# A change to a kernel

A Trainium2 kernel in raw Bass. Each change is traced through the code before it is run; then its result is given, and at the end why.

## The inputs

From the reference program:

~~~python
kernel_name = 'mk_xattn_ffn_d1_seqx_r2_e5b600'
~~~

The reference program's inputs, by name, type and shape:

~~~text
x: float32 [16, 224, 512]
ctx_768: float32 [16, 750, 384]
mask_BxS2_bk0: bool [16, 750]
L0_xattn_W_q: float32 [512, 512]
L0_xattn_W_k: float32 [384, 512]
L0_xattn_W_v: float32 [384, 512]
L0_xattn_W_o: float32 [512, 512]
L0_xattn_b_o: float32 [512]
L0_ffn_Wr: float32 [512, 8]
L0_ffn_W1: float32 [8, 512, 2048]
L0_ffn_W2: float32 [8, 2048, 512]
~~~

## The kernel

This version passes the check below. Parts that the changes do not touch are left out, as marked.

~~~python
from contextlib import ExitStack
import concourse.bass as bass
from concourse import mybir
F32 = mybir.dt.float32
F32R = mybir.dt.float32r
I32 = mybir.dt.int32
U32 = mybir.dt.uint32
U8 = mybir.dt.uint8
ALU = mybir.AluOpType
ACT = mybir.ActivationFunctionType
AX = mybir.AxisListType
B, S, D = 16, 224, 512
SK, DC = 750, 384
# ... lines 14 to 19 left out
KC = 125
NKEY = 2 * KC
DCH, CCH = D // 128, DC // 128
# ... lines 23 to 28 left out
CAPT = (CAP + 127) // 128
BLK = 3
# ... lines 31 to 34 left out
def f32(ap):
    return ap.bitcast(F32)
def wait_unless_first(engine, sem, value):
    if not isinstance(value, int) or value > 0:
        engine.wait_ge(sem, value)
def held(engine, passed, sem, value):
    engine.wait_ge(sem, value)
    engine.sem_inc(passed, 1)
def preamble(nc, T, A):
    with ExitStack() as ctx:
# ... lines 45 to 47 left out
        sem = lambda n: ctx.enter_context(nc.semaphore(n))
        b_in, mask_in, cleared, ident_done = sem("b_in"), sem("mask_in"), sem("cleared"), sem("ident_done")
        flag_step, flag_sum, filled = sem("flag_step"), sem("flag_sum"), sem("filled")
# ... lines 51 to 59 left out
        def _(pool):
            pool.memset(T["ident"][:], 0.0).then_inc(cleared, 1)
# ... lines 62 to 68 left out
        def _(dve):
# ... lines 70 to 72 left out
            nc.vector.tensor_reduce(m01[:, 0:1], mrow[:, 0:SK - NKEY], AX.X, ALU.max).then_inc(flag_step, 1)
            nc.vector.tensor_reduce(m01[:, 1:2], mrow[:, SK - NKEY:SK], AX.X, ALU.max).then_inc(flag_step, 1)
# ... lines 75 to 97 left out
PARTS = {"wv": (0, CCH), "wq": (CCH, DCH), "wk": (CCH + DCH, CCH), "wo": (2 * CCH + DCH, DCH)}
# ... lines 99 to 140 left out
def attention_short(nc, T, A):
    with ExitStack() as ctx:
        def sb(name, shape, dt=F32):
            return ctx.enter_context(nc.sbuf_tensor(name, shape, dt))
        def psum(name):
            return ctx.enter_context(nc.psum_tensor(name, [128, 512], F32))
        def sem(name):
            return ctx.enter_context(nc.semaphore(name))
# ... lines 149 to 152 left out
        xT = [sb(f"xT_{k}", [128, DCH, TP * R], F32R) for k in ("hi", "lo")]
# ... lines 154 to 171 left out
        m_in, xr_in = sem("m_in"), sem("xr_in")
        x2_out, xn2_out = sem("x2_out"), sem("xn2_out")
        proj_mm, proj_hi, proj_done = sem("proj_mm"), sem("proj_hi"), sem("proj_done")
        s_mm, masked, exped, recip, normed = sem("s_mm"), sem("masked"), sem("exped"), sem("recip"), sem("normed")
        t_mm, pt_hi, pt_lo = sem("t_mm"), sem("pt_hi"), sem("pt_lo")
        o_mm, o_hi, o_lo = sem("o_mm"), sem("o_hi"), sem("o_lo")
        st1_done, var1, eps1, rs1_done, xn_done = sem("st1_done"), sem("var1"), sem("eps1"), sem("rs1_done"), sem("xn_done")
        st2_done, var2, eps2, rs2_done, xn2_done = sem("st2_done"), sem("var2"), sem("eps2"), sem("rs2_done"), sem("xn2_done")
        biased, lg_copied, lg_t, mbias, zeros = sem("biased"), sem("lg_copied"), sem("lg_t"), sem("mbias"), sem("zeros")
        passed = sem("passed")
        w_in, w_hi, w_lo = [sem(f"w_in{i}") for i in range(NS)], sem("w_hi_done"), sem("w_lo_done")
        rows = lambda ap, p, t=TP: ap.rearrange("(q t r) d -> q r t d", t=t, r=R)[bass.ds(p, 1)].rearrange("o r t d -> (o r) t d")
# ... lines 184 to 202 left out
        def _(sp):
# ... lines 204 to 206 left out
            def iteration(p, nxt):
                sp.dma_start(xr[:], rows(A["x"], p)).then_inc(xr_in, 16)
# ... lines 209 to 216 left out
                sp.dma_start(rows(A["out"][0:NTOK, :], p), xr[:]).then_inc(x2_out, 16)
                sp.wait_ge(xn2_done, TP * p + TP)
                sp.dma_start(rows(A["xn2"], p), xn2[:]).then_inc(xn2_out, 16)
# ... lines 220 to 222 left out
            for name, (at, n) in PARTS.items():
                for c in range(at, at + n):
                    if c >= NS:
                        sp.wait_ge(w_lo, c - NS + 1)
                    sp.dma_start(ring_slots[c % NS], A[name][(c - at) * 128:(c - at + 1) * 128, :]).then_inc(w_in[c % NS], 16)
# ... lines 228 to 232 left out
        def _(pool):
            def rstd(n, var_sem, mv, rs, e_sem, out_sem, cols):
                pool.wait_ge(var_sem, n)
                nc.gpsimd.tensor_tensor(rs, mv, T["eps"][0:R, 0:cols], ALU.add).then_inc(e_sem, 1)
# ... lines 237 to 240 left out
            def iteration(p, nxt):
                pool.wait_ge(xr_in, 16 * p + 16)
                for t in range(TP):
                    nc.gpsimd.tensor_tensor(xr[:, t, :], xr[:, t, :], T["bias"][:], ALU.add).then_inc(biased, 1)
                for u in range(NU):
                    pool.wait_ge(exped, NU * p + u + 1)
                    nc.gpsimd.tensor_tensor(rsum[:, u % 4, :], ssum[:, u % 4, :], T["minus_one"][0:R, :], ALU.pow).then_inc(recip, 1)
                    pool.wait_ge(recip, NU * p + u + 1)
                    nc.gpsimd.tensor_tensor(P[:, u % 4], P[:, u % 4], rsum[:, u % 4, :].unsqueeze(2).to_broadcast([R, 2, NKEY]),
                                            ALU.mult).then_inc(normed, 1)
# ... lines 251 to 263 left out
        def _(act):
            def split_hi(p, nxt, kind, i):
                act.wait_ge(proj_mm, ring(p, nxt, kind, i) + 1)
                src = bank(p, nxt, kind, i)
                if kind == "fx":
                    nc.scalar.activation(xT[0][:, i, :], src[:, 0:TP * R], ACT.Copy).then_inc(proj_hi, 1)
                elif kind == "fc":
                    nc.scalar.activation(cT[0][:, i, :], src[:, 0:TP * KC], ACT.Copy).then_inc(proj_hi, 1)
                elif kind == "v":
                    nc.scalar.activation(v_sb[0][:, i, :, 0:64], v_half(src, 0), ACT.Copy)
                    nc.scalar.activation(v_sb[0][:, i, :, 128:192], v_half(src, 1), ACT.Copy).then_inc(proj_hi, 1)
                elif kind == "q":
                    nc.scalar.activation(qz[0][0][0:64, i % 2, :], src[0:64, 0:TP * R], ACT.Copy)
                    nc.scalar.activation(qz[1][0][64:128, i % 2, :], src[64:128, 0:TP * R], ACT.Copy).then_inc(proj_hi, 1)
                else:
                    nc.scalar.activation(kT[0][:, i % 2, :], src[:, 0:TP * KC], ACT.Copy).then_inc(proj_hi, 1)
            def iteration(p, nxt):
                for kind, i in split_steps(nxt):
                    if kind in SPLIT:
                        split_hi(p, nxt, kind, i)
                    elif kind == "s":
# ... lines 285 to 289 left out
                        e.then_inc(exped, 1)
                    elif kind == "t":
                        act.wait_ge(t_mm, NU * p + i + 1)
                        nc.scalar.activation(pT[0][:, i % 2, :], psT[i % 2][0:KC, 0:2 * S], ACT.Copy).then_inc(pt_hi, 1)
                    elif kind == "o" and i % 2:
                        j, hp, b = i // 2, i // 4, (i // 2) % 2
                        act.wait_ge(o_mm, NU // 2 * p + j + 1)
                        nc.scalar.activation(oT[0][:, hp, b * S:(b + 1) * S], psO[j % 2][:, 0:S], ACT.Copy).then_inc(o_hi, 1)
            def split_weight(name):
                at, n = PARTS[name]
                for c in range(at, at + n):
                    act.wait_ge(w_in[c % NS], 16 * (c // NS + 1))
                    nc.scalar.activation(T["w_hi"][:, c, :], ring_slots[c % NS], ACT.Copy).then_inc(w_hi, 1)
# ... lines 303 to 314 left out
        def _(dve):
            def split_lo(p, nxt, kind, i):
# ... lines 317 to 330 left out
                nc.vector.tensor_tensor(o, a, f32(h), ALU.subtract).then_inc(proj_done, 1)
# ... lines 332 to 349 left out
            def mask_bias(n):
                dve.wait_ge(m_in, 32 * n)
                nc.vector.tensor_scalar(mb[:], m_sb[:], 1.0, BIG, ALU.subtract, ALU.mult).then_inc(mbias, 1)
                dve.wait_ge(mbias, n)
            def tail_stats(p, nxt, t):
# ... lines 355 to 357 left out
                nc.vector.tensor_tensor(xr[:, t, :], bank(p, nxt, "wo", t)[0:R, :], xr[:, t, :], ALU.add).then_inc(proj_done, 1)
# ... lines 359 to 362 left out
            def tail_apply(p, t):
                dve.wait_ge(rs2_done, TP * p + t + 1)
                nc.vector.tensor_scalar(xn2[:, t, :], xr[:, t, :], mv2[:, t, 0:1], rs2[:, t:t + 1],
                                        ALU.subtract, ALU.mult).then_inc(xn2_done, 1)
            def iteration(p, nxt):
                for kind, i in steps(nxt):
# ... lines 369 to 388 left out
                    elif kind == "t":
                        dve.wait_ge(pt_hi, NU * p + i + 1)
                        nc.vector.tensor_tensor(pT[1][:, i % 2, :], psT[i % 2][0:KC, 0:2 * S], f32(pT[0][:, i % 2, :]),
                                                ALU.subtract).then_inc(pt_lo, 1)
                    elif kind == "o" and i % 2:
                        j, hp, b = i // 2, i // 4, (i // 2) % 2
                        dve.wait_ge(o_hi, NU // 2 * p + j + 1)
                        nc.vector.tensor_tensor(oT[1][:, hp, b * S:(b + 1) * S], psO[j % 2][:, 0:S],
                                                f32(oT[0][:, hp, b * S:(b + 1) * S]), ALU.subtract).then_inc(o_lo, 1)
# ... lines 398 to 423 left out
            def split_weight(name):
                at, n = PARTS[name]
                for c in range(at, at + n):
                    dve.wait_ge(w_hi, c + 1)
                    nc.vector.tensor_tensor(T["w_lo"][:, c, :], ring_slots[c % NS], f32(T["w_hi"][:, c, :]),
                                            ALU.subtract).then_inc(w_lo, 1)
# ... lines 430 to 439 left out
        def _(pe):
            ident = T["ident"]
# ... lines 442 to 447 left out
            def w(name):
                at, n = PARTS[name]
                return [T["w_hi"][:, at:at + n, :], T["w_lo"][:, at:at + n, :]]
            wq, wk, wv, wo = w("wq"), w("wk"), w("wv"), w("wo")
            def proj(p, nxt, kind, i, n):
                at = ring(p, nxt, kind, i)
                out = bank(p, nxt, kind, i)
                if (p is not None or at >= 2) and (kind, i) not in (("tt", 0), ("tt", 1)):
                    last = {("q", 0): ("wo", TP - 1), ("k", 0): ("v", 1), ("tt", 2): ("tt", 0),
                            ("tt", 3): ("tt", 1)}.get((kind, i)) if p is not None else None
                    pe.wait_ge(proj_done, ring(p, nxt, *last) + 1 if last else at - 1)
# ... lines 459 to 496 left out
            def iteration(p, nxt):
                for kind, i in steps(nxt):
                    hp, b, h = i // 4, (i // 2) % 2, i % 2
                    if kind == "s":
# ... lines 501 to 507 left out
                        for it in range(2):
                            at = b * S + it * R
# ... lines 510 to 552 left out
def attention_general(nc, T, A):
    with ExitStack() as ctx:
        def sb(name, shape, dt=F32):
            return ctx.enter_context(nc.sbuf_tensor(f"g_{name}", shape, dt))
        def sem(name):
            return ctx.enter_context(nc.semaphore(f"g_{name}"))
        NK, HALF = SK // KC, SK // 2
# ... lines 560 to 564 left out
        xT, cT = sb("xT", [128, DCH, 2 * R]), sb("cT", [128, CCH, SK])
# ... lines 566 to 570 left out
        w_in, x_in, c_in, m_in, xr_in, out_done, xn2_out = (sem("w_in"), sem("x_in"), sem("c_in"), sem("m_in"), sem("xr_in"),
                                                            sem("out_done"), sem("xn2_out"))
        made, taken, step, masked, exped, normed = sem("made"), sem("taken"), sem("step"), sem("masked"), sem("exped"), sem("normed")
        passed = sem("passed")
        var, eps, rs_done, xn_done, x2_done, xn2_done = (sem("var"), sem("eps"), sem("rs_done"), sem("xn_done"), sem("x2_done"),
                                                         sem("xn2_done"))
# ... lines 577 to 580 left out
        def _(sp):
            sp.wait_ge(T["x_in"], 16)
            sp.wait_ge(T["c_in"], 32)
            for name, (at, n) in PARTS.items():
                sp.dma_start(w[:, at:at + n, :], A[name].rearrange("(c p) n -> p c n", p=128)).then_inc(w_in, 16)
            clear_dump_rows(sp, T, A)
            with sp.Fori(0, B) as b:
                rows = lambda ap: ap.rearrange("(q t r) d -> q r t d", t=2, r=R)[bass.ds(b, 1)].rearrange("o r t d -> (o r) t d")
                sp.wait_ge(taken, 1 + TAKEN * b)
                sp.dma_start(x_sb[:], rows(A["x"])).then_inc(x_in, 16)
                sp.dma_start(xr[:], rows(A["x"])).then_inc(xr_in, 16)
                sp.dma_start(c_sb[:], A["ctx"].rearrange("q (c r) d -> q r c d", r=KC)[bass.ds(b, 1)]
                             .rearrange("o r c d -> (o r) c d")).then_inc(c_in, 16)
                sp.dma_start(m_sb[:], A["mask"][bass.ds(b, 1), :].partition_broadcast(R)).then_inc(m_in, 16)
                sp.wait_ge(x2_done, 2 * b + 2)
                sp.dma_start(rows(A["out"][0:NTOK, :]), xr[:]).then_inc(out_done, 16)
                sp.wait_ge(xn2_done, 2 * b + 2)
                sp.dma_start(rows(A["xn2"]), xn2[:]).then_inc(xn2_out, 16)
# ... lines 599 to 601 left out
        def _(pool):
            def rstd(n, cols, v, r):
                pool.wait_ge(var, n)
                nc.gpsimd.tensor_tensor(r, v, T["eps"][0:R, 0:cols], ALU.add).then_inc(eps, 1)
# ... lines 606 to 612 left out
        def _(act):
            with act.Fori(0, B) as b:
                for i in range(2 * H):
                    act.wait_ge(masked, 2 * H * b + i + 1)
                    nc.scalar.activation(P[:], P[:], ACT.Exp, bias=nmin[:, 2:3], scale=-1.0, accum_out=ssum[:, 0:1]).then_inc(exped, 1)
        @block.vector
        def _(dve):
            dve.sem_inc(taken, 1)
            with dve.Fori(0, B) as b:
                done = [0]
                def then(ins):
                    done[0] += 1
                    ins.then_inc(step, 1)
# ... lines 626 to 634 left out
                for it in range(2):
                    nc.vector.tensor_scalar(x_sb[:, it, :], x_sb[:, it, :], mv[:, it, 0:1], rs[:, it:it + 1],
                                            ALU.subtract, ALU.mult).then_inc(xn_done, 1)
# ... lines 638 to 640 left out
                for n, (kind, i, it) in enumerate(ORDER):
# ... lines 642 to 657 left out
                    elif kind == "s":
# ... lines 659 to 664 left out
                        dve.wait_ge(exped, 2 * H * b + 2 * i + it + 1)
                        nc.vector.reciprocal(ssum[:, 1:2], ssum[:, 0:1]).then_inc(normed, 1)
# ... lines 667 to 676 left out
                    elif kind == "wo":
                        nc.vector.tensor_tensor(xr[:, it, :], ps[0][0:R, :], xr[:, it, :], ALU.add).then_inc(x2_done, 1)
# ... lines 679 to 682 left out
                        nc.vector.tensor_scalar(xn2[:, it, :], xr[:, it, :], mv[:, it, 0:1], rs[:, it:it + 1],
                                                ALU.subtract, ALU.mult).then_inc(xn2_done, 1)
# ... lines 685 to 687 left out
                        last = nc.vector.tensor_copy(T["logits"][:, :, bass.ds(2 * b + it, 1)].rearrange("p e o -> p (e o)"),
                                                     ps[0][0:R, 0:E])
# ... lines 690 to 693 left out
        def _(pe):
            ident = T["ident"]
# ... lines 696 to 700 left out
            with pe.Fori(0, B) as b:
                for n, (kind, i, it) in enumerate(ORDER):
# ... lines 703 to 710 left out
                    elif kind == "cT":
                        pe.wait_ge(c_in, 16 * b + 16)
                        for j in range(NK):
                            at = j % (NK // 2) * KC
# ... lines 715 to 727 left out
                    elif kind == "pT":
                        for j in range(NK):
                            at = j % (NK // 2) * R
# ... lines 731 to 742 left out
def over_experts(ap):
    return ap.rearrange("p e t -> p t e")
def each_expert(ap):
    return ap.unsqueeze(1).to_broadcast([R, E, NT])
# ... lines 747 to 750 left out
PIECES = 4
WPAIRS = FCH // 2
EARLY = 2
# ... lines 754 to 760 left out
def load_pair(sp, T, A, e, pair):
    w = A["w1"][bass.ds(e, 1)].rearrange("o (c p) f -> p (o c) f", p=128)
    sp.dma_start(T["stage"][:, pair % 2, 0:2, :].rearrange("p j (c f) -> p (j c) f", c=2),
                 w[:, :, pair * 256:(pair + 1) * 256]).then_inc(T["w_in"][pair % 2], 16)
    w = A["w2"][bass.ds(e, 1)].rearrange("o (c p) n -> p (o c) n", p=128)
    sp.dma_start(T["stage"][:, pair % 2, 2:4, :], w[:, 2 * pair:2 * pair + 2, :]).then_inc(T["w_in"][pair % 2], 16)
def split_pair_hi(act, nc, T, e, pair, j):
    act.wait_ge(T["w_in"][pair % 2], 32 * (WPAIRS // 2 * e + pair // 2 + 1))
    nc.scalar.activation(piece(T, 0, pair, j), staged(T, pair, j), ACT.Copy).then_inc(T["w_hi_done"], 1)
def split_pair_lo(engine, T, e, pair, j):
    engine.wait_ge(T["w_hi_done"], PIECES * (WPAIRS * e + pair) + j + 1)
    engine.tensor_tensor(piece(T, 1, pair, j), staged(T, pair, j), f32(piece(T, 0, pair, j)), ALU.subtract).then_inc(T["w_lo_done"], 1)
def select(dve, nc, T, W, then):
    rank, red, eq, sel = W["rank"], W["red"], W["eq"], W["sel"]
    src = T["logits"]
    for k in range(2):
# ... lines 777 to 781 left out
        if k == 0:
            then(nc.vector.scalar_tensor_tensor(out=flat(W["rest"][:]), in0=flat(sel[:, 0]), scalar=-BIG, in1=flat(T["logits"][:]),
                                                op0=ALU.mult, op1=ALU.add))
            src = W["rest"]
def gates(dve, nc, T, then, shifted, exped):
    z, red = T["z"], T["gate_red"]
    then(nc.vector.tensor_reduce(red[:, 0, :], over_experts(T["logits"][:]), AX.X, ALU.max))
    nc.vector.tensor_tensor(z, T["logits"][:], each_expert(red[:, 0, :]), ALU.subtract).then_inc(shifted, 1)
    dve.wait_ge(exped, 1)
    then(nc.vector.tensor_reduce(red[:, 1, :], over_experts(z), AX.X, ALU.add))
    then(nc.vector.reciprocal(red[:, 2, :], red[:, 1, :]))
    then(nc.vector.tensor_tensor(T["gate"], z, each_expert(red[:, 2, :]), ALU.mult))
    then(nc.vector.tensor_tensor(T["gate"], T["gate"], T["has"], ALU.mult))
def exponentials(act, nc, T, shifted, exped):
    act.wait_ge(shifted, 1)
    nc.scalar.activation(T["z"], T["z"], ACT.Exp).then_inc(exped, 1)
def ranks_before(dve, nc, T, then, marks):
    before = T["before"]
    then(nc.vector.tensor_tensor_scan(flat(before[:]), flat(T["not_first"][:]), flat(T["keep"][:]), 0.0, ALU.mult, ALU.add))
    nc.vector.tensor_tensor(before[:], before[:], T["keep"][:], ALU.subtract).then_inc(marks, 1)
# ... lines 802 to 804 left out
    nc.tensor.matmul(pos, T["after"][:], flat(T["keep"][:]), start=True, stop=False)
    nc.tensor.matmul(pos, T["ones_m"][:], flat(T["before"][:]), start=False, stop=True).then_inc(placed, 1)
def router(nc, T, A):
    with ExitStack() as ctx:
        def sb(name, shape, dt=F32):
            return ctx.enter_context(nc.sbuf_tensor(name, shape, dt))
        def sem(name):
            return ctx.enter_context(nc.semaphore(name))
        W = {"rank": sb("rank", [R, E, NT]), "rest": sb("rest", [R, E, NT]), "eq": sb("eq", [R, E, NT]),
             "sel": sb("sel", [R, 2, E, NT]), "red": sb("red", [R, 3, NT])}
# ... lines 815 to 819 left out
        iotas, consts, step, counted, counts = sem("iotas"), sem("consts"), sem("step"), sem("counted"), sem("counts")
        marks, placed = sem("marks"), sem("placed")
        block = ctx.enter_context(nc.Block())
        @block.sync
        def _(sp):
            for pair in range(EARLY):
                load_pair(sp, T, A, 0, pair)
# ... lines 827 to 842 left out
        def _(dve):
            done = [0]
            def then(ins):
                done[0] += 1
                ins.then_inc(step, 1)
# ... lines 848 to 851 left out
            then(nc.vector.tensor_tensor(T["has"][:], W["sel"][:, 0], W["sel"][:, 1], ALU.add))
            nc.vector.tensor_reduce(cnt[:], T["has"][:], AX.X, ALU.add).then_inc(counts, 1)
            then(nc.vector.tensor_copy(T["keep"][:], T["has"][:]))
# ... lines 855 to 857 left out
            then(nc.vector.tensor_reduce(over[:, 0:1], ps[0:1, 0:E], AX.X, ALU.max))
# ... lines 859 to 868 left out
            then(nc.vector.tensor_copy(T["ids"][:], id_i[:]))
        @block.scalar
        def _(act):
            for pair in range(EARLY):
                for j in range(PIECES):
                    split_pair_hi(act, nc, T, 0, pair, j)
# ... lines 875 to 881 left out
def threshold(nc, T):
    with ExitStack() as ctx:
        def sb(name, shape, dt=F32):
            return ctx.enter_context(nc.sbuf_tensor(name, shape, dt))
        def sem(name):
            return ctx.enter_context(nc.semaphore(name))
        low, cand, bit, add_i = sb("low", [R, E], I32), sb("cand", [R, E], I32), sb("bit", [R, E], I32), sb("add_i", [R, E], I32)
        take, cnt, quota = sb("take", [R, E]), sb("tcnt", [R, E]), sb("quota", [R, E])
        ge, above, tie, before = sb("ge", [R, E, NT]), sb("above", [R, E, NT]), sb("tie", [R, E, NT]), sb("before_t", [R, E, NT])
        ps = ctx.enter_context(nc.psum_tensor("th_ps", [128, 512], F32))
        step, part, counted, ranked = sem("th_step"), sem("th_part"), sem("th_counted"), sem("th_ranked")
        gate_step, shifted, exped, marks, placed = sem("th_gate"), sem("th_shifted"), sem("th_exped"), sem("th_marks"), sem("th_placed")
        BITS = 30
        SETUP, PER = 2, 7
        block = ctx.enter_context(nc.Block())
        @block.vector
        def _(dve):
            def then(ins, at):
                ins.then_inc(step, 1)
                dve.wait_ge(step, at)
            gated = [0]
            def then_gate(ins):
                gated[0] += 1
                ins.then_inc(gate_step, 1)
                dve.wait_ge(gate_step, gated[0])
            gates(dve, nc, T, then_gate, shifted, exped)
            then(nc.vector.memset(low[:], 0), 1)
            then(nc.vector.memset(bit[:], 1 << (BITS - 1)), 2)
            with dve.Fori(0, BITS) as i:
                at = SETUP + PER * i
                then(nc.vector.tensor_tensor(cand[:], low[:], bit[:], ALU.bitwise_or), at + 1)
                then(nc.vector.tensor_tensor(ge[:], T["gate"][:], each_token(cand[:].bitcast(F32)), ALU.is_ge), at + 2)
                then(nc.vector.tensor_tensor(ge[:], ge[:], T["has"][:], ALU.mult), at + 3)
                nc.vector.tensor_reduce(cnt[:], ge[:], AX.X, ALU.add).then_inc(part, 1)
                dve.wait_ge(counted, i + 1)
                then(nc.vector.tensor_scalar(take[:], ps[0:R, 0:E], float(CAP) - 0.5, None, ALU.is_gt), at + 4)
                then(nc.vector.tensor_tensor(add_i[:], take[:], bit[:], ALU.mult), at + 5)
                then(nc.vector.tensor_tensor(low[:], low[:], add_i[:], ALU.bitwise_or), at + 6)
                then(nc.vector.tensor_scalar(bit[:], bit[:], 1, None, ALU.logical_shift_right), at + 7)
            n = SETUP + PER * BITS
            least = each_token(low[:].bitcast(F32))
            then(nc.vector.tensor_tensor(above[:], T["gate"][:], least, ALU.is_gt), n + 1)
            then(nc.vector.tensor_tensor(above[:], above[:], T["has"][:], ALU.mult), n + 2)
            then(nc.vector.tensor_tensor(tie[:], T["gate"][:], least, ALU.is_equal), n + 3)
            then(nc.vector.tensor_tensor(tie[:], tie[:], T["has"][:], ALU.mult), n + 4)
            nc.vector.tensor_reduce(cnt[:], above[:], AX.X, ALU.add).then_inc(part, 1)
            dve.wait_ge(counted, BITS + 1)
            then(nc.vector.tensor_scalar(quota[:], ps[0:R, 0:E], -1.0, float(CAP), ALU.mult, ALU.add), n + 5)
            then(nc.vector.tensor_tensor_scan(flat(before[:]), flat(T["not_first"][:]), flat(tie[:]), 0.0, ALU.mult, ALU.add), n + 6)
            nc.vector.tensor_tensor(before[:], before[:], tie[:], ALU.subtract).then_inc(part, 1)
            dve.wait_ge(ranked, 1)
            then(nc.vector.tensor_tensor(ge[:], ps[0:R, 0:E * NT].rearrange("p (e t) -> p e t", e=E), each_token(quota[:]), ALU.is_lt), n + 7)
            then(nc.vector.tensor_tensor(tie[:], tie[:], ge[:], ALU.mult), n + 8)
            then(nc.vector.tensor_tensor(T["keep"][:], above[:], tie[:], ALU.add), n + 9)
            ranks_before(dve, nc, T, then_gate, marks)
# ... lines 937 to 943 left out
            nc.tensor.matmul(ps[0:R, 0:E * NT], T["after"][:], flat(tie[:]), start=True, stop=False)
# ... lines 945 to 950 left out
        def _(act):
            exponentials(act, nc, T, shifted, exped)
            act.wait_ge(placed, 1)
        @block.sync
        def _(sp):
            sp.wait_ge(placed, 1)
TILES = ((0, 1, 8), (2, 3, 7), (4, 5, 6))
NBLOCKS = E * NBLK
GROUP = 4
# ... lines 960 to 965 stand in the diff
def experts(nc, T, A):
    with ExitStack() as ctx:
        def sb(name, shape, dt=F32):
            return ctx.enter_context(nc.sbuf_tensor(name, shape, dt))
        def psum(name):
            return ctx.enter_context(nc.psum_tensor(name, [128, 512], F32))
        def sem(name):
            return ctx.enter_context(nc.semaphore(name))
        w1, w2 = T["w1"], T["w2"]
        xg, ys = T["xg"], T["ys"]
        xT = [[sb(f"xgT{i}_{k}", [128, DCH, BLK * 128], F32R) for k in ("hi", "lo")] for i in range(2)]
        hT = [sb(f"hT_{k}", [128, 2, BLK * 128], F32R) for k in ("hi", "lo")]
        onehot, moves = sb("onehot", [R, 2, GROUP, 128], F32R), sb("moves", [R, NT, CAPT, 4], F32R)
        eq_t, early_ids = sb("eq_t", [R, NT, EVEN]), sb("early_ids", [R, NT, EVEN], F32R)
        slot, gsum = sb("slot", [128, CAPT, 4]), sb("gsum", [128, 3, CAPT])
        gid = [sb(f"gid{i}", [128, CAPT], I32) for i in range(2)]
        sid = [sb(f"sid{i}", [128, CAPT], I32) for i in range(2)]
# ... lines 983 to 988 stand in the diff
        prep, gated, shifted, exped, early_done = sem("prep"), sem("gated"), sem("shifted"), sem("exped"), sem("early_done")
        eq_done, moves_done, onehot_done, slot_mm, slot_step, ids_ready = (
            sem("eq_done"), sem("moves_done"), sem("onehot_done"), sem("slot_mm"), sem("slot_step"), sem("ids_ready"))
        cleared = sem("y_cleared")
        block = ctx.enter_context(nc.Block())
        def cols(k):
            return sum(tile_rows(k, t) for t in range(BLK))
        def refresh(n, f):
            e, k = divmod(n, NBLK)
            if n == 0:
                return (0, EARLY + f // 2, 2 * (f % 2)) if f < 2 * (WPAIRS - EARLY) else None
            if k == NBLK - 1 and f >= 2 and e + 1 < E:
                return e + 1, (f - 2) // 2, 2 * (f % 2)
# ... lines 1002 to 1007 stand in the diff
        def _(sp):
            for e in range(E):
                for pair in range(EARLY if e == 0 else 0, WPAIRS):
                    sp.wait_ge(T["w_lo_done"], PIECES * (WPAIRS * e + pair - 1))
                    load_pair(sp, T, A, e, pair)
            sp.wait_ge(scattered, 16 * CAPT * E)
        @block.gpsimd
        def _(pool):
            def gather(n):
                e, k = divmod(n, NBLK)
# ... lines 1018 to 1029 stand in the diff
                    m, c = tile_rows(k, t), TILES[k][t]
                    pool.wait_ge(y_done, BLK * n + t + 1)
                    nc.gpsimd.indirect_dma_start(
                        out=A["out"], out_offset=bass.IndirectOffsetOnAxis(ap=sid[e % 2][0:m, c:c + 1].bitcast(U32), axis=0),
                        in_=ys[0:m, t, :], in_offset=None, compute_op=ALU.add).then_inc(scattered, 16)
            gather(0)
            gather(1)
            for n in range(NBLOCKS):
                if n + 2 < NBLOCKS:
                    gather(n + 2)
                scatter(n)
        @block.scalar
# ... lines 1042 to 1057 stand in the diff
                    r = refresh(n, f)
                    if r:
                        if n and r[2]:
                            act.wait_ge(y_mm, FCH * n + f - 1)
                        for j in (r[2], r[2] + 1):
                            split_pair_hi(act, nc, T, r[0], r[1], j)
        @block.vector
# ... lines 1065 to 1071 stand in the diff
                if e:
                    dve.wait_ge(moves_done, e)
                nc.vector.tensor_tensor(eq_t[:], T["iota_t"][:].unsqueeze(1).to_broadcast([R, NT, EVEN]),
                                        T["slot_tile"][:, e, :].unsqueeze(2).to_broadcast([R, NT, EVEN]),
                                        ALU.is_equal).then_inc(eq_done, 1)
            def slot_moves(e):
                if e:
                    dve.wait_ge(eq_done, e + 1)
                    dve.wait_ge(slot_mm, GROUPS * (e + 1))
                nc.vector.tensor_tensor(moves[:], eq_t[:, :, 0:CAPT].unsqueeze(3).to_broadcast([R, NT, CAPT, 4]),
                                        T["vals"][:, e, :, :].unsqueeze(2).to_broadcast([R, NT, CAPT, 4]),
                                        ALU.mult).then_inc(moves_done, 1)
            def slot_onehot(e, table, q):
                if GROUPS * table + q >= 2:
                    dve.wait_ge(slot_mm, GROUPS * table + q - 1)
                nc.vector.tensor_tensor(onehot[:, q % 2], T["iota"][:].unsqueeze(1).to_broadcast([R, GROUP, 128]),
                                        T["slot_row"][:, e, q * GROUP:(q + 1) * GROUP].unsqueeze(2).to_broadcast([R, GROUP, 128]),
                                        ALU.is_equal).then_inc(onehot_done, 1)
            def early_slots():
                slot_tiles(0)
                dve.wait_ge(eq_done, 1)
                nc.vector.tensor_tensor(early_ids[:], eq_t[:], T["ids"][:].unsqueeze(2).to_broadcast([R, NT, EVEN]),
                                        ALU.mult).then_inc(early_done, 1)
                for q in range(GROUPS):
                    slot_onehot(0, 0, q)
                dve.wait_ge(slot_mm, GROUPS)
                nc.vector.tensor_copy(gid[0][:], psI[:, 0:CAPT]).then_inc(ids_ready, 1)
            def slot_ids(e):
                def then(ins, at):
                    ins.then_inc(slot_step, 1)
                    dve.wait_ge(slot_step, SLOT_STEPS * e + at)
                dve.wait_ge(slot_mm, GROUPS * (e + 2))
# ... lines 1104 to 1106 left out
                if e:
                    nc.vector.tensor_copy(gid[e % 2][:], slot[:, :, 0]).then_inc(ids_ready, 1)
                nc.vector.tensor_tensor(gate[e % 2][:], slot[:, :, 1], slot[:, :, 2], ALU.add)
                then(nc.vector.tensor_tensor(gsum[:, 0, :], slot[:, :, 3], T["dump"][:], ALU.mult), 2)
                then(nc.vector.tensor_tensor(gsum[:, 1, :], T["dump"][:], gsum[:, 0, :], ALU.subtract), 3)
                then(nc.vector.tensor_tensor(gsum[:, 2, :], gsum[:, 1, :], slot[:, :, 0], ALU.add), 4)
                nc.vector.tensor_copy(sid[e % 2][:], gsum[:, 2, :])
            def y_out(n):
                e, k = divmod(n, NBLK)
                dve.wait_ge(y_mm, FCH * (n + 1))
                if n:
                    dve.wait_ge(scattered, 16 * BLK * n)
# ... lines 1119 to 1132 stand in the diff
                ready[0] += 1
                ins.then_inc(prep, 1)
                dve.wait_ge(prep, ready[0])
            pos = psI[0:R, 0:E * NT].rearrange("p (e t) -> p e t", e=E)
            then(nc.vector.scalar_tensor_tensor(out=T["slot_tile"][:], in0=pos, scalar=1.0, in1=T["keep"][:], op0=ALU.add, op1=ALU.mult))
            then(nc.vector.tensor_scalar(T["pos_i"], T["slot_tile"][:], -1.0, None, ALU.add))
            then(nc.vector.tensor_scalar(T["row_i"], T["pos_i"], 127, None, ALU.bitwise_and))
            then(nc.vector.tensor_copy(T["slot_row"][:], T["row_i"]))
# ... lines 1141 to 1165 stand in the diff
                    m = cols(k)
                    dve.wait_ge(h_hi, FCH * n + f + 1)
                    nc.vector.scalar_tensor_tensor(out=hT[1][:, f % 2, 0:m], in0=psH[f % 2][:, 0:m], scalar=0.0,
                                                   in1=f32(hT[0][:, f % 2, 0:m]), op0=ALU.max, op1=ALU.subtract).then_inc(h_lo, 1)
                    if f == 0 and n:
                        y_out(n - 1)
                    c = turned(n, f)
                    if c is not None:
                        split_x(n + 1, c)
                    r = refresh(n, f)
                    if r:
# ... lines 1177 to 1182 stand in the diff
            y_out(NBLOCKS - 1)
        @block.tensor
        def _(pe):
            def product(out, stationary, moving, chunks, first, last):
                for c in chunks:
                    for j, (a, b) in enumerate(((0, 0), (0, 1), (1, 0))):
                        mm = nc.tensor.matmul(out, stationary(a, c), moving(b, c), start=first and c == chunks[0] and j == 0,
                                              stop=last and c == chunks[-1] and j == 2, skip_group_check=True)
                return mm
# ... lines 1192 to 1211 stand in the diff
                    pe.wait_ge(h_lo, FCH * n + f - 1)
                product(psH[f % 2][:, 0:m], lambda a, c: w1[a][:, c, f * 128:(f + 1) * 128], lambda b, c: xT[n % 2][b][:, c, 0:m],
                        range(DCH), True, True).then_inc(h_mm, 1)
            def output(n, f, tiles):
                pe.wait_ge(h_lo, FCH * n + f + 1)
                for t in range(tiles):
                    m = tile_rows(n % NBLK, t)
                    if f == 0 and n:
                        pe.wait_ge(y_done, BLK * (n - 1) + t + 1)
                    mm = product(psY[t][0:m, :], lambda a, c: hT[a][:, f % 2, t * 128:t * 128 + m], lambda b, c: w2[b][:, f, :],
                                 range(1), f == 0, f == FCH - 1)
                mm.then_inc(y_mm, 1)
            def early_product(q):
# ... lines 1225 to 1227 left out
                for t in range(GROUP):
                    mm = nc.tensor.matmul(psI[:, 0:EVEN], onehot[:, q % 2, t, :], early_ids[:, q * GROUP + t, :],
                                          start=q == 0 and t == 0, stop=q == GROUPS - 1 and t == GROUP - 1, skip_group_check=True)
                mm.then_inc(slot_mm, 1)
            def slot_product(e, q):
                pe.wait_ge(onehot_done, GROUPS * (e + 1) + q + 1)
                if q == 0:
                    pe.wait_ge(moves_done, e + 1)
                    pe.wait_ge(ids_ready, e + 1 if e == 0 else e)
                for t in range(GROUP):
                    mm = nc.tensor.matmul(psI[:, 0:CAPT * 4], onehot[:, q % 2, t, :],
                                          moves[:, q * GROUP + t].rearrange("p a v -> p (a v)"),
                                          start=q == 0 and t == 0, stop=q == GROUPS - 1 and t == GROUP - 1, skip_group_check=True)
                mm.then_inc(slot_mm, 1)
            def steps_from_one(n, tiles):
                e, k = divmod(n, NBLK)
                for f in range(1, FCH):
                    hidden(n, f, tiles)
# ... lines 1246 to 1253 stand in the diff
            def more(n):
                return nc.values_load(T["more"][0:1, n:n + 1], engines=(mybir.EngineType.PE,), min_val=0,
# ... lines 1256 to 1263 stand in the diff
            for n in range(NBLOCKS):
                with pe.If(full == 1):
                    steps_from_one(n, BLK)
                with pe.Else():
                    steps_from_one(n, BLK - 1)
                if n + 1 < NBLOCKS:
                    hidden(n + 1, 0, BLK)
                    full = more(n + 1)
                output(n, FCH - 1, BLK)
def persistent(nc, ctx):
    sb = lambda name, shape, dt=F32: ctx.enter_context(nc.sbuf_tensor(name, shape, dt))
    return {
        "ident": sb("ident", [128, 128]), "ones": sb("ones", [128, 1]), "mhalf": sb("mhalf", [128, TP]), "eps": sb("eps", [128, TP]),
        "minus_one": sb("minus_one", [128, 2]),
        "flag": sb("flag", [1, 1], I32), "logits": sb("logits", [R, E, NT]),
    }
def routing(nc, ctx):
    sb = lambda name, shape, dt=F32: ctx.enter_context(nc.sbuf_tensor(name, shape, dt))
    xg, ys = sb("xg", [128, BLK, D]), sb("ys", [128, BLK, D])
    table = lambda of, i: of[0:R, i // 2, i % 2 * E * NT:(i % 2 + 1) * E * NT].rearrange("p (e t) -> p e t", e=E)
    return {
        "xg": xg, "ys": ys,
        "keep": table(xg, 0), "not_first": table(xg, 1), "before": table(xg, 2),
        "pos_i": table(xg, 3).bitcast(I32), "row_i": table(xg, 4).bitcast(I32),
        "gate": table(ys, 0), "has": table(ys, 1), "z": table(ys, 2), "gate_hi": table(ys, 3).bitcast(F32R),
        "gate_red": ys[0:R, 2, 0:3 * NT].rearrange("p (k t) -> p k t", k=3),
        "vals": sb("vals", [R, E, NT, 4]), "slot_tile": sb("slot_tile", [R, E, NT]), "slot_row": sb("slot_row", [R, E, NT]),
        "ones_m": sb("ones_m", [R, R]), "after": sb("after", [R, R]), "iota": sb("iota", [R, 128]),
        "iota_t": sb("iota_t", [R, CAPT + 1]), "dump": sb("dump", [128, CAPT]), "ids": sb("ids", [R, NT]),
        "more": sb("more", [1, E * NBLK], I32),
        "psI": ctx.enter_context(nc.psum_tensor("psI", [128, 512], F32)),
    }
def expert_weights(nc, T, ctx):
    T["w1"] = [ctx.enter_context(nc.sbuf_tensor(f"w1_{k}", [128, DCH, F], F32R)) for k in ("hi", "lo")]
    T["w2"] = [ctx.enter_context(nc.sbuf_tensor(f"w2_{k}", [128, FCH, D], F32R)) for k in ("hi", "lo")]
    T["stage"] = ctx.enter_context(nc.sbuf_tensor("stage", [128, 2, PIECES, 512], F32))
# ... lines 1300 to 1303 left out
def build(nc, x, ctx, mask, wq, wk, wv, wo, bo, wr, w1, w2, out):
# ... lines 1305 to 1307 left out
    with ExitStack() as stack:
        T = persistent(nc, stack)
        T["dump_cleared"] = stack.enter_context(nc.semaphore("dump_cleared"))
        with ExitStack() as att:
            sb = lambda name, shape, dt=F32: att.enter_context(nc.sbuf_tensor(name, shape, dt))
            T["w_hi"], T["w_lo"] = sb("w_hi", [128, WCH, D], F32R), sb("w_lo", [128, WCH, D], F32R)
            T["bias"], T["wr"] = sb("bias", [R, D]), sb("wr", [128, DCH, E])
# ... lines 1315 to 1347 left out
~~~

## The check

Each version is built for the chip and then run in the instruction-level simulator with its race detector on. The run must end, and the outputs must be finite and agree with the reference within bounds. A version can fail by a data race, a semaphore race, a deadlock, NaN or inf, wrong values, a read of memory that it has not written, or a refusal by the build. The simulator fills memory that was never written with NaN and refuses most reads of bytes that still belong to an earlier tile.

## Change 1, to the kernel above

~~~diff
--- before.py
+++ after.py
@@ -960,6 +960,7 @@
 GROUPS = NT // GROUP
 SLOT_STEPS = 4
 EVEN = CAPT + 1
+FIRST_TABLE = 3
 TURN_AT = 8
 def tile_rows(k, t):
     return min(128, CAP - TILES[k][t] * 128)
@@ -983,6 +984,7 @@
         gate = [sb(f"slot_gate{i}", [128, CAPT]) for i in range(2)]
         psY, psH, psX, psI = [psum(f"psY{i}") for i in range(BLK)], [psum("psH0"), psum("psH1")], [psum("psX0"), psum("psX1")], T["psI"]
         gathered, scattered = sem("gathered"), sem("scattered")
+        first_in = [sem(f"first_in{t}") for t in range(BLK)]
         x_mm, x_hi, x_lo = sem("x_mm"), sem("x_hi"), sem("x_lo")
         h_mm, h_hi, h_lo = sem("h_mm"), sem("h_hi"), sem("h_lo")
         y_mm, y_done = sem("y_mm"), sem("y_done")
@@ -1002,6 +1004,8 @@
             if k == 0 and f < 2:
                 return e, WPAIRS - 1, 2 * f
             return None
+        def turned_rows(t, rows):
+            return psX[t % 2][:, 0:DCH * 128].rearrange("p (c r) -> p c r", c=DCH)[:, :, 0:rows]
         def turned(n, f):
             return f - TURN_AT if n + 1 < NBLOCKS and 0 <= f - TURN_AT < DCH else None
         @block.sync
@@ -1018,12 +1022,12 @@
                 if k == 0:
                     pool.wait_ge(ids_ready, e + 1)
                 if n:
-                    pool.wait_ge(x_mm, DCH * n)
+                    pool.wait_ge(x_mm, BLK + DCH * (n - 1))
                 for t in range(BLK):
                     m, c = tile_rows(k, t), TILES[k][t]
                     nc.gpsimd.indirect_dma_start(
                         out=xg[0:m, t, :], out_offset=None, in_=A["xn2"],
-                        in_offset=bass.IndirectOffsetOnAxis(ap=gid[e % 2][0:m, c:c + 1].bitcast(U32), axis=0)).then_inc(gathered, 16)
+                        in_offset=bass.IndirectOffsetOnAxis(ap=gid[e % 2][0:m, c:c + 1].bitcast(U32), axis=0)).then_inc(gathered if n else first_in[t], 16)
             def scatter(n):
                 e, k = divmod(n, NBLK)
                 for t in range(BLK):
@@ -1042,16 +1046,19 @@
         def _(act):
             def split_x(n, c):
                 m = cols(n % NBLK)
-                act.wait_ge(x_mm, DCH * n + c + 1)
+                act.wait_ge(x_mm, BLK + DCH * (n - 1) + c + 1)
                 nc.scalar.activation(xT[n % 2][0][:, c, 0:m], psX[c % 2][:, 0:m], ACT.Copy).then_inc(x_hi, 1)
-            exponentials(act, nc, T, shifted, exped)
-            for c in range(DCH):
-                split_x(0, c)
+            for t in range(BLK):
+                rows = tile_rows(0, t)
+                act.wait_ge(x_mm, t + 1)
+                nc.scalar.activation(xT[0][0][:, :, t * 128:t * 128 + rows], turned_rows(t, rows), ACT.Copy).then_inc(x_hi, 1)
             for n in range(NBLOCKS):
                 m = cols(n % NBLK)
                 for f in range(FCH):
                     act.wait_ge(h_mm, FCH * n + f + 1)
                     nc.scalar.activation(hT[0][:, f % 2, 0:m], psH[f % 2][:, 0:m], ACT.Relu).then_inc(h_hi, 1)
+                    if n == 0 and f == 0:
+                        exponentials(act, nc, T, shifted, exped)
                     c = turned(n, f)
                     if c is not None:
                         split_x(n + 1, c)
@@ -1065,7 +1072,7 @@
         def _(dve):
             def split_x(n, c):
                 m = cols(n % NBLK)
-                dve.wait_ge(x_hi, DCH * n + c + 1)
+                dve.wait_ge(x_hi, BLK + DCH * (n - 1) + c + 1)
                 nc.vector.tensor_tensor(xT[n % 2][1][:, c, 0:m], psX[c % 2][:, 0:m], f32(xT[n % 2][0][:, c, 0:m]),
                                         ALU.subtract).then_inc(x_lo, 1)
             def slot_tiles(e):
@@ -1119,14 +1126,42 @@
                 for t in range(BLK):
                     m, c = tile_rows(k, t), TILES[k][t]
                     nc.vector.tensor_scalar(ys[0:m, t, :], psY[t][0:m, :], gate[e % 2][0:m, c:c + 1], None, ALU.mult).then_inc(y_done, 1)
+            def first_gates(f):
+                z, red, gate_of, vals = T["z"], T["gate_red"], T["gate"], T["vals"]
+                if f == 0:
+                    nc.vector.tensor_reduce(red[:, 0, :], over_experts(T["logits"][:]), AX.X, ALU.max).then_inc(gated, 1)
+                    dve.wait_ge(gated, 1)
+                    nc.vector.tensor_tensor(z, T["logits"][:], each_expert(red[:, 0, :]), ALU.subtract).then_inc(shifted, 1)
+                if f == 1:
+                    dve.wait_ge(exped, 1)
+                    nc.vector.tensor_reduce(red[:, 1, :], over_experts(z), AX.X, ALU.add).then_inc(gated, 1)
+                    dve.wait_ge(gated, 2)
+                    nc.vector.reciprocal(red[:, 2, :], red[:, 1, :]).then_inc(gated, 1)
+                if f == 2:
+                    dve.wait_ge(gated, 3)
+                    nc.vector.tensor_tensor(gate_of, z, each_expert(red[:, 2, :]), ALU.mult).then_inc(gated, 1)
+                    nc.vector.tensor_copy(vals[:, :, :, 0], each_expert(T["ids"][:]))
+                if f == 3:
+                    dve.wait_ge(gated, 4)
+                    nc.vector.tensor_tensor(gate_of, gate_of, T["has"], ALU.mult).then_inc(gated, 1)
+                    nc.vector.memset(vals[:, :, :, 3], 1.0)
+                if f == 4:
+                    dve.wait_ge(gated, 5)
+                    nc.vector.tensor_copy(T["gate_hi"], gate_of).then_inc(gated, 1)
+                    dve.wait_ge(gated, 6)
+                    nc.vector.tensor_copy(vals[:, :, :, 1], f32(T["gate_hi"]))
+                    nc.vector.tensor_tensor(vals[:, :, :, 2], gate_of, f32(T["gate_hi"]), ALU.subtract).then_inc(gated, 1)
             def next_slots(e, f):
-                if f == 1 and e:
+                at = f - (FIRST_TABLE if e == 0 else 0)
+                if at == 1 and e:
                     slot_tiles(e)
-                if f == 2:
+                if at == 2:
+                    if e == 0:
+                        dve.wait_ge(gated, 7)
                     slot_moves(e)
-                if 3 <= f < 3 + GROUPS:
-                    slot_onehot(e, e + 1, f - 3)
-                if f == 3 + GROUPS + 2:
+                if 3 <= at < 3 + GROUPS:
+                    slot_onehot(e, e + 1, at - 3)
+                if at == 3 + GROUPS + 1:
                     slot_ids(e)
             ready = [0]
             def then(ins):
@@ -1141,25 +1176,17 @@
             then(nc.vector.scalar_tensor_tensor(out=flat(T["slot_tile"][:]), in0=flat(T["slot_tile"][:]), scalar=-1.0,
                                                 in1=flat(T["slot_row"][:]), op0=ALU.add, op1=ALU.subtract))
             early_slots()
+            for pair in range(EARLY):
+                for j in range(PIECES):
+                    split_pair_lo(nc.vector, T, 0, pair, j)
             for bank in (*psH, psY[BLK - 1]):
                 s = nc.vector.memset(bank[:], 0.0)
             s.then_inc(cleared, 1)
-            gate_steps = [0]
-            def then_gate(ins):
-                gate_steps[0] += 1
-                ins.then_inc(gated, 1)
-                dve.wait_ge(gated, gate_steps[0])
-            gates(dve, nc, T, then_gate, shifted, exped)
-            then_gate(nc.vector.tensor_copy(T["gate_hi"], T["gate"]))
-            nc.vector.tensor_copy(T["vals"][:, :, :, 0], each_expert(T["ids"][:]))
-            nc.vector.tensor_copy(T["vals"][:, :, :, 1], f32(T["gate_hi"]))
-            nc.vector.tensor_tensor(T["vals"][:, :, :, 2], T["gate"], f32(T["gate_hi"]), ALU.subtract)
-            then_gate(nc.vector.memset(T["vals"][:, :, :, 3], 1.0))
-            for pair in range(EARLY):
-                for j in range(PIECES):
-                    split_pair_lo(nc.vector, T, 0, pair, j)
-            for c in range(DCH):
-                split_x(0, c)
+            for t in range(BLK):
+                rows = tile_rows(0, t)
+                dve.wait_ge(x_hi, t + 1)
+                nc.vector.tensor_tensor(xT[0][1][:, :, t * 128:t * 128 + rows], turned_rows(t, rows),
+                                        f32(xT[0][0][:, :, t * 128:t * 128 + rows]), ALU.subtract).then_inc(x_lo, 1)
             for n in range(NBLOCKS):
                 e, k = divmod(n, NBLK)
                 for f in range(FCH):
@@ -1177,6 +1204,7 @@
                         for j in (r[2], r[2] + 1):
                             split_pair_lo(nc.vector, T, r[0], r[1], j)
                     if n == 0:
+                        first_gates(f)
                         next_slots(0, f)
                     if k == 1 and e + 1 < E:
                         next_slots(e + 1, f)
@@ -1192,20 +1220,27 @@
             def turn(n, c):
                 k = n % NBLK
                 if c == 0:
-                    pe.wait_ge(gathered, 16 * BLK * (n + 1))
-                if DCH * n + c >= 2:
-                    pe.wait_ge(x_lo, DCH * n + c - 1)
+                    pe.wait_ge(gathered, 16 * BLK * n)
+                pe.wait_ge(x_lo, BLK + DCH * (n - 1) + c - 1)
                 at = 0
                 for t in range(BLK):
                     m = tile_rows(k, t)
                     mm = nc.tensor.transpose(psX[c % 2][:, at:at + m], xg[0:m, t, c * 128:(c + 1) * 128], T["ident"][0:m, 0:m])
                     at += m
                 mm.then_inc(x_mm, 1)
+            def turn_first(t):
+                m = tile_rows(0, t)
+                pe.wait_ge(first_in[t], 16)
+                if t == BLK - 1:
+                    pe.wait_ge(x_lo, 1)
+                for c in range(DCH):
+                    mm = nc.tensor.transpose(psX[t % 2][:, c * 128:c * 128 + m], xg[0:m, t, c * 128:(c + 1) * 128], T["ident"][0:m, 0:m])
+                mm.then_inc(x_mm, 1)
             def hidden(n, f, tiles):
                 e, k = divmod(n, NBLK)
                 m = cols(k) if tiles == BLK else tiles * 128
                 if f == 0:
-                    pe.wait_ge(x_lo, DCH * (n + 1))
+                    pe.wait_ge(x_lo, BLK + DCH * n)
                 if k == 0 and f % 2 == 0:
                     pe.wait_ge(T["w_lo_done"], PIECES * (WPAIRS * e + f // 2 + 1))
                 if FCH * n + f >= 2:
@@ -1246,8 +1281,8 @@
                     c = turned(n, f)
                     if c is not None:
                         turn(n + 1, c)
-                    if n == 0 and 4 <= f < 4 + GROUPS:
-                        slot_product(0, f - 4)
+                    if n == 0 and 4 <= f - FIRST_TABLE < 4 + GROUPS:
+                        slot_product(0, f - FIRST_TABLE - 4)
                     if k == 1 and e + 1 < E and 4 <= f < 4 + GROUPS:
                         slot_product(e + 1, f - 4)
                     output(n, f - 1, tiles)
@@ -1256,8 +1291,8 @@
                                       max_val=1, skip_runtime_bounds_check_because="it is a comparison's result")
             for q in range(GROUPS):
                 early_product(q)
-            for c in range(DCH):
-                turn(0, c)
+            for t in range(BLK):
+                turn_first(t)
             pe.wait_ge(cleared, 1)
             hidden(0, 0, BLK)
             full = more(0)
~~~

### Trace

1. The hunks, in diff order.
 - `FIRST_TABLE = 3`: a constant.
 - `first_in[0..2]`: three new semaphores.
 - `turned_rows`: a view of `psX[t % 2]` as `[128, DCH, rows]`.
 - Pool `gather`: the wait becomes `x_mm >= BLK + DCH * (n - 1)`; gather 0 counts on `first_in[t]`, later ones on `gathered`.
 - Scalar engine: block 0 is split per tile, `x_mm` values are re-based, and `exponentials` moves into the loop at n=0, f=0, after the Relu.
 - Vector `split_x`: the `x_hi` value is re-based.
 - Vector `first_gates(f)`: new, over `z`, `gate_red`, `gate`, `gate_hi`, `vals`; counts on `gated`, `shifted`, `exped`.
 - `next_slots`: shifted by 3 for e=0; `slot_ids` moves from at=13 to at=12.
 - Vector prologue: `gates` and the `vals` fill are removed, the early weight splits come before the clears, and the `x_lo` split is per tile.
 - Vector loop: `first_gates(f)` under `n == 0`.
 - PE `turn`, `turn_first`, `hidden`, slot products and prologue: `gathered`, `first_in`, `x_lo`, `x_mm` values and the f offset.

2. Gather counts. Gather 0 raises each `first_in[t]` to 16, and `turn_first(t)` waits `first_in[t]` at 16, so each semaphore carries one DMA. For n=1, `gathered` must reach 16*3*1 = 48 after gather 1's three DMAs; for n=2 it must reach 96. Could gather 1 overwrite `xg` too early? It waits `x_mm >= 3`, the three `turn_first` increments; gather 2 waits for 7. These agree.

3. The psX banks. Tile 0 uses bank 0, tile 1 bank 1, and tile 2 bank 0 again after `pe.wait_ge(x_lo, 1)`. For n=1, c=0 the wait is `x_lo >= 3 + 0 + 0 - 1 = 2`, while bank 0 was last used by tile 2, whose split is the third `x_lo`. Is the reuse early? `hidden(0, 0, BLK)` has already waited `x_lo >= BLK + 0 = 3` on the same queue, so bank 0 is drained. n=1, c=1 waits 3, c=2 waits 4 and c=3 waits 5, each naming the last user of its bank. For n=2, c=0 the wait is 6, the split of n=1, c=2 in bank 0. The banks hold.

4. Per-tile transposes. Each puts four column blocks of at most 128 fp32 into one 2 KiB bank, and `turned_rows` reads only the rows written. `xT[0]` receives columns t*128 to t*128+rows, the same packing that `hidden` reads up to `cols(0)`. Both readers are the scalar and vector engines, which may read PSUM; the vector split takes one PSUM input and one SBUF input.

5. The `gated` chain. f=0 makes 1, f=1 makes 2 and 3, f=2 makes 4, f=3 makes 5, f=4 makes 6 and 7. `slot_moves(0)` runs at f=5 after `gated >= 7`. One-hots run at f=6 and on, and products begin at f=7, each after its one-hot. The counts match.

6. The crossing between the scalar and vector engines at n=0, f=0. The scalar order is: wait `h_mm >= 1`; Relu, raising `h_hi` to 1; then the new `exponentials(act, nc, T, shifted, exped)`, whose first line is `act.wait_ge(shifted, 1)`. Only after that come `turned`, then `r = refresh(n, f)` and `split_pair_hi`.
 The vector order is: wait `h_hi >= 1`; the `h_lo` instruction; no `y_out` as n=0; `turned(0, 0)` is None because 0 - 8 is negative; then `r = refresh(n, f)` with its `split_pair_lo(nc.vector, T, r[0], r[1], j)`; and only then `if n == 0:` with `first_gates(f)`.
 Does refresh return work at f=0? `if n == 0: return (0, EARLY + f // 2, 2 * (f % 2)) if f < 2 * (WPAIRS - EARLY)` gives (0, 2, 0) provided `WPAIRS > 2`. `WPAIRS = FCH // 2`, and `TURN_AT = 8` with four chunks makes the passing code use f up to 11, so FCH is at least 12 and WPAIRS at least 6. The tuple is returned.

7. The count that the vector engine needs. `split_pair_lo` for e=0, pair=2, j=0 waits `T["w_hi_done"] >= 4 * (0 + 2) + 0 + 1 = 9`. Who raises it? The router's scalar block splits `EARLY` pairs of `PIECES`, which is 8. The ninth increment can only be `split_pair_hi(act, nc, T, 0, 2, 0)`, in the scalar loop's refresh at n=0, f=0. That instruction stands behind `act.wait_ge(shifted, 1)`.
 Who raises this `shifted`? It is the local semaphore in `experts`; `threshold` has its own `th_shifted`. In `experts` the prologue call of `gates` is removed, leaving only `first_gates(0)`, which stands behind the vector wait for 9. So the scalar engine waits for the vector engine's `first_gates(0)`, and the vector engine waits for the scalar engine's ninth split. Neither queue can pass.

8. Is there another route out? The scalar and vector queues are strict FIFO by the Trainium skill's PSUM page, and a semaphore wait in program order holds what follows. No other engine increments `shifted` or `w_hi_done` in the printed lines; `split_pair_hi` is written for the scalar engine only. The old code avoided the crossing, because `shifted` was raised in the vector prologue and the exponential ran before the scalar loop. The cycle does not depend on the data: `refresh(0, 0)` is fixed when the kernel is built.

9. Is the point reached at all? The early splits in the vector prologue need 8 `w_hi_done`, which the router supplies. `cleared` follows, then three `x_lo` after three `x_hi`. `hidden(0, 0)` waits `cleared`, `x_lo >= 3` and `w_lo_done >= 4`, all met, and gives `h_mm` 1. Both engines therefore enter f=0 and stop there. The PE queue goes on only until it needs a later `h_lo` or `w_lo_done`; f=4 needs `w_lo_done >= 12`, which never arrives.

10. Remaining places. `slot_ids(0)` runs at f=15 and needs `slot_mm >= 16`; the products run at f=7 to 14, so its count fits if FCH is 16, though the line that sets FCH is left out. For e≥1, `slot_ids` at f=12 follows products at f=4 to 11. The `ys` tables last until f=4 and `y_out(0)` writes `ys` at n=1.

11. Weighing. The bank reuse, the gather counts and the gate chain all close. The cycle of steps 6 and 7 is certain on every schedule and is met in the first f trip of the expert phase, before any output of that phase. No unordered access was found ahead of it. The forecast is a hang: the scalar engine stands on `shifted >= 1` and the vector engine on `w_hi_done >= 9`.

Verdict before the run: it deadlocks (chance of passing: 3 in 100).

### Result

The version deadlocked.

~~~text
DeadlockException: Deadlock detected!
simulate(): machine quiescent with 64 timeline(s) still parked — deadlock:
  core 0 I-10355: parked on SemWait { wait: SyncWait { sync_type: semaphore, id: 201, ant_name: Some("h_lo"), wait_mode: sem_ge_imm, wait_value: Some(2), wait_reg: None }, receive_overhead_ns: 29 }
  core 0 I-10373: pa
~~~

## Trying a fix

Steps 6 and 7 found this fault. The printed wait, `h_lo >= 2`, is the PE's in `output(0, 1)`: the vector engine, held at `w_hi_done >= 9`, gave only one `h_lo`. The message is cut at I-10373. The repair puts the exponential after its own trip's weight splits.

~~~diff
--- before.py
+++ after.py
@@ -1058,6 +1058,4 @@
                     act.wait_ge(h_mm, FCH * n + f + 1)
                     nc.scalar.activation(hT[0][:, f % 2, 0:m], psH[f % 2][:, 0:m], ACT.Relu).then_inc(h_hi, 1)
-                    if n == 0 and f == 0:
-                        exponentials(act, nc, T, shifted, exped)
                     c = turned(n, f)
                     if c is not None:
@@ -1069,4 +1067,6 @@
                         for j in (r[2], r[2] + 1):
                             split_pair_hi(act, nc, T, r[0], r[1], j)
+                    if n == 0 and f == 0:
+                        exponentials(act, nc, T, shifted, exped)
         @block.vector
         def _(dve):
~~~

The scalar engine now raises `w_hi_done` to 10 before it waits for `shifted`, so both vector splits of f=0 pass and `first_gates(0)` runs. The vector engine first needs `exped` at f=1, after the scalar engine has passed f=0. No count changes. The remaining risk is a fault later in the loop: `slot_ids(0)` at f=15 needs FCH to be at least 16, likely so, and its products end at f=14. Chance of passing: 88 in 100.

The patched version passed the check.

The run confirms that the cycle is gone and that the rest of change 1 passes in the simulator; the patched version was not run on a chip. The patch cures the fault. It gives up only the exponential's place ahead of the f=0 weight splits. The forecast's f=15 and f=14 rest on GROUPS being 8, a guess at left-out lines, as does FCH of at least 16. No other printed place needs mending.

## Why change 1 failed

The rule is that two in-order queues must not each hold, behind a wait, the increment that the other needs first. It comes from the code, with the Trainium skill's statement that these queues are strict FIFO. Before the change, `shifted` was raised in the vector prologue and the exponential ran before the scalar loop. A chip would hang too (not run): its skill page on hangs lists unsatisfiable semaphore waits as a cause.

The trace in hindsight. The forecast was right. Steps 6 and 7 decided it, by setting the order of calls in the two f=0 bodies against the count 9.

One false detail stands in step 3: of the waits at c=1, 2 and 3 it says "each naming the last user of its bank". For n=1, c=1 the wait is 3, while bank 1 was last used by tile 1, whose split is the second `x_lo`; the wait is merely stronger than needed.

Step 10 left FCH open, and step 6 inferred its lower bound; the cycle needs just refresh at f=0. The patched version keeps these lines, so its pass bears out the counts of step 5 and settles the doubt of step 10, as far as the simulator goes.

To carry over. When a wait or an increment is moved on an in-order queue, for instance from a prologue into a loop body, list the calls around its new place on both queues and check that the two do not each hold, behind a wait, the increment that the other needs first.
